# A change to a kernel

A Trainium2 kernel in raw Bass. Each change is traced through the code before it is run; then its result is given, and at the end why.

## The inputs

From the reference program:

~~~python
kernel_name = 'mk_adaln_d1_jaxref_r8_59bf88'
~~~

The reference program's inputs, by name, type and shape:

~~~text
L0_attn_x: float32 [8, 256, 256]
L0_attn_w_qkv: float32 [6144, 256]
L0_attn_w_out: float32 [256, 2048]
L0_ffn_gate_w: float32 [8, 256]
L0_ffn_w1: float32 [8, 512, 256]
L0_ffn_w2: float32 [8, 256, 512]
L0_ffn_w3: float32 [8, 512, 256]
L0_c: float32 [8, 256]
L0_wmod: float32 [256, 1536]
~~~

## The kernel

This version passes the check below. Parts that the changes do not touch are left out, as marked.

~~~python
from contextlib import ExitStack
import concourse.bass as bass
from concourse import mybir
F32 = mybir.dt.float32
F16 = mybir.dt.float16
I32 = mybir.dt.int32
ALU = mybir.AluOpType
ACT = mybir.ActivationFunctionType
AX = mybir.AxisListType
P = 128
B, S, D = 8, 256, 256
H, DH = 16, 128
E, F = 8, 512
T = B * S
NT = T // P
TT = S // P
KT = D // P
NMOD = 6
EPS = 1e-5
GATE_FLOOR = 0.25
W_UP = 64.0
V_UP = 16.0
P_UP = 256.0
O_UP = 16.0
PASSES = ((0, 0), (0, 1), (1, 0))
HQ = 4
NG = H // HQ
FT = F // P
FW = 2 * KT * F + FT * D
FPART = FW // NG
NB = 2 * T // P + E - 1
XR = E * T
G_UP = 16.0
FAR = 3.0e38
JITTER = 0.02
M16_AT, EXP_AT, ROUTE_OPS, TABLE_OPS = 13, 14, 26, 24
CHAIN = {"first": 0, "second": 7, "both": 12, "kept": 15, "weights": 17, "rows": 22}
LATE = ["gate", "add", "statistics", "moments", "normalise", "shift", "transpose", "logits",
        "first", "second", "both", "kept", "weights", "rows", "scatter 0", "scatter 1"]
PREP = ["normalise", "transpose", "modulate", "low half"]
TABLE = 24 + E * NT + 2 * NB * E
WCOLS = H * 3 * KT * DH
WALL = WCOLS + H * D
NCH = 16
CH = WALL // NCH
STAGES = 4
SOON = 3
# ... lines 48 to 52 left out
def build(nc, x, c, wmod, rope, wall, gate_w, fw, table, out, mscr, wscr, xrows, yrows):
    with ExitStack() as ctx:
        def sb(name, shape, dt=F32):
            return ctx.enter_context(nc.sbuf_tensor(name, shape, dt))
        def bank(name):
            return ctx.enter_context(nc.psum_tensor(name, [P, 512], F32))
        def sem(name):
            return ctx.enter_context(nc.semaphore(name))
# ... lines 61 to 70 left out
        xs = sb("xs", [P, NT, D])
        stage = sb("stage", [P, STAGES, CH])
# ... lines 73 to 79 left out
        g_abs = sb("g_abs", [B, 2 * D])
        m_row = sb("m_row", [B, 4, D])
        mB = sb("mB", [P, 4, D])
        held = sb("held", [P, 1])
        zeros = sb("zeros", [P, 512])
        stats = sb("stats", [P, NT, 6])
        mv = sb("mv", [P, NT, 2])
        rstd = sb("rstd", [P, NT])
        half_neg = sb("half_neg", [P, NT])
        z = sb("z", [P, TT, D])
        hmod = sb("hmod", [P, KT, S])
        h2 = sb("h2", [P, TT, D])
        h2T = sb("h2T", [P, KT, S])
        gw_sb = sb("gw_sb", [P, KT * E])
        ident = sb("ident", [P, P])
        qkc = sb("qkc", [P, 2, 512])
        rot = sb("rot", [P, 2, 512])
# ... lines 97 to 104 left out
        table_sb = sb("table_sb", [P, TABLE])
        tri16 = sb("tri16", [P, P], F16)
        ones16 = sb("ones16", [P, P], F16)
        lg = sb("lg", [P, 2, TT, E])
        hit = sb("hit", [P, TT, E])
        best = sb("best", [P, TT])
        top = sb("top", [P, 2, TT])
        sel = sb("sel", [P, 2, NT, E])
        absl = sb("absl", [P, 2, TT, E])
        diff = sb("diff", [P, 2, TT, E])
        keep = sb("keep", [P, 2, TT, E])
        ediff = sb("ediff", [P, 2, TT, E])
        psum_ = sb("psum_", [P, 2, TT])
        wts = sb("wts", [P, 2, NT])
        m16 = sb("m16", [P, TT, E], F16)
        base = sb("base", [P, E])
        row = sb("row", [P, TT, E])
        srow = sb("srow", [P, 2, TT, E])
        slot = sb("slot", [P, 2, NT])
        slot_i = sb("slot_i", [P, 2, TT], I32)
        cnt = sb("cnt", [P, E])
        over = sb("over", [P, E, NT])
        ends = sb("ends", [P, 2, E])
        shift = sb("shift", [P, E])
        moved = sb("moved", [P, 2 * NT, E])
        ypos = sb("ypos", [P, 2, NT])
        ypos_i = sb("ypos_i", [P, 2, NT], I32)
        bcmp = sb("bcmp", [P, NB, E])
        bexp = sb("bexp", [P, NB])
        brow = sb("brow", [P, NB])
        btab = sb("btab", [P, 2, NB], I32)
        xg = sb("xg", [P, 2, D])
        xT = sb("xT", [P, 2, 2, KT, P], F16)
        th = sb("th", [P, F])
        ua = sb("ua", [P, F])
        gg = sb("gg", [P, F])
        gT = sb("gT", [P, 2, FT, P], F16)
        y_sb = sb("y_sb", [P, 2, D])
        yg = stage[:, 0:2, :].rearrange("p a (j n) -> p (a j) n", n=D) \
            .rearrange("p (r j) n -> p r j n", j=2)
        gbB = stage[:, 2:4, :].rearrange("p a (j n) -> p (a j) n", n=D)
        t_first = table_sb[:, 0:TT * E].rearrange("p (t e) -> p t e", e=E)
        t_base = table_sb[:, 16:24]
        t_thr = table_sb[:, 24:24 + E * NT].rearrange("p (e k) -> p e k", k=NT)
        o = 24 + E * NT
        t_blk = table_sb[:, o:o + NB * E].rearrange("p (k e) -> p k e", e=E)
        t_exp = table_sb[:, o + NB * E:o + 2 * NB * E].rearrange("p (k e) -> p k e", e=E)
        b_qk, b_v, b_t, b_pt, b_s, b_pv, b_acc, b_ln = (
            bank(n) for n in ("b_qk", "b_v", "b_t", "b_pt", "b_s", "b_pv", "b_acc", "b_ln"))
        b_a = (b_qk, b_v)
        x_in, x_rest_in, small_in, w_in = sem("x_in"), sem("x_rest_in"), sem("small_in"), [sem(f"w_in{i}") for i in range(STAGES)]
# ... lines 156 to 175 left out
        scattered, bt, btab_done = sem("scattered"), sem("bt"), sem("btab_done")
        xg_in = [sem(f"xg_in{i}") for i in range(2)]
        y_st = [sem(f"y_st{i}") for i in range(2)]
        xt_mm, a_mm, gt_mm, b_mm, y_mm = (sem(n) for n in ("xt_mm", "a_mm", "gt_mm", "b_mm", "y_mm"))
        x_hi, tanhed, g_hi, y_out = (sem(n) for n in ("x_hi", "tanhed", "g_hi", "y_out"))
        x_lo, u_done, g_lo, gg_done = (sem(n) for n in ("x_lo", "u_done", "g_lo", "gg_done"))
        yg_in = [sem(f"yg_in{i}") for i in range(4)]
        gb_in, fin, fin_done, stored = sem("gb_in"), sem("fin"), sem("fin_done"), sem("stored")
        block = ctx.enter_context(nc.Block())
        def batch_steps(n, step, late, prep, first=None):
            for g in range(NG):
                for j in range(HQ):
                    if first:
                        first(g * HQ + j)
                    step(n * H + (g * HQ + j), j, n, g * HQ + j, g)
                    if late:
                        late(n - 1, LATE[g * HQ + j])
                    if prep and g * HQ + j < len(PREP):
                        prep(n + 1, PREP[g * HQ + j])
        def run_heads(step, late, prep, first, eng):
            for piece in PREP:
                prep(0, piece)
            for i in range(-HQ, 0):
                first(i)
                step(i, i % HQ, 0, i, 0)
            batch_steps(0, step, None, prep, first)
            with eng.Fori(1, B - 1) as n:
                batch_steps(n, step, late, prep)
            batch_steps(B - 1, step, late, None)
            for piece in ["project"] + LATE:
                late(B - 1, piece)
# ... lines 207 to 221 left out
        def wait(eng, s, value):
            if not (isinstance(value, int) and value <= 0):
                eng.wait_ge(s, value)
        def all_blocks(step, eng):
            for k in range(-2, 2):
                step(k, k % 2, (k - k % 2) // 2)
            with eng.Fori(1, (NB - 5) // 2) as r:
                for j in range(2):
                    step(r * 2 + j, j, r)
            for k in range((NB - 5) // 2 * 2, NB):
                step(k, k % 2, k // 2)
        def has(k, ahead):
            return not isinstance(k, int) or 0 <= k + ahead < NB
        @block.sync
        def _(sp):
            xt = x.rearrange("(t p) n -> p t n", p=P)
            sp.dma_start(xs[:, 0:TT, :], xt[:, 0:TT, :]).then_inc(x_in, 16)
            for k in range(STAGES):
                sp.dma_start(stage[:, k, :], wall[:, k * CH:(k + 1) * CH]).then_inc(w_in[k], 16)
            sp.dma_start(xs[:, TT:NT, :], xt[:, TT:NT, :]).then_inc(x_rest_in, 16)
            for k in range(STAGES, NCH):
                sp.wait_ge(w_lo, k + 1 - STAGES)
                sp.dma_start(stage[:, k % STAGES, :], wall[:, k * CH:(k + 1) * CH]) \
                    .then_inc(w_in[k % STAGES], 16)
                if k == NCH // 2:
                    sp.wait_ge(g_done, 3)
                    sp.dma_start(mscr, m_row[:, :, :].rearrange("b k n -> b (k n)")).then_inc(g_out, 16)
            sp.wait_ge(w_lo, NCH - STAGES + 1)
            sp.dma_start(stage[:, 0, 0:FPART], fw[0, :, 0:FPART]).then_inc(fw_in, 16)
            sp.wait_ge(g_out, 16)
            sp.dma_start(mB[:, :, :], mscr[0:1, :].partition_broadcast(P)).then_inc(m_in, 16)
            def part_out(b, g):
                sp.wait_ge(fw_lo, b * NG + (g + 1))
                dst = wscr[b, :, :, g * FPART:(g + 1) * FPART] if isinstance(b, int) else \
                    wscr[bass.ds(b, 1), :, :, g * FPART:(g + 1) * FPART].squeeze(0)
                sp.dma_start(dst, split16[:, :, :]).then_inc(fw_out, 16)
            def part_in(b, g):
                src = fw[b, :, g * FPART:(g + 1) * FPART] if isinstance(b, int) else \
                    fw[bass.ds(b, 1), :, g * FPART:(g + 1) * FPART].squeeze(0)
                sp.dma_start(stage[:, 0, 0:FPART], src).then_inc(fw_in, 16)
            def next_part(b, g):
                part_out(b, g)
                if isinstance(g, int) and g + 1 < NG:
                    part_in(b, g + 1)
                elif not isinstance(b, int):
                    part_in(b + 1, 0)
            next_part(0, 0)
            next_part(0, 1)
            with sp.Fori(1, B) as b:
                next_part(b - 1, 2)
                next_part(b - 1, 3)
                next_part(b, 0)
                next_part(b, 1)
                sp.wait_ge(h2_done, b * 2)
                sp.dma_start(mB[:, :, :], mscr[bass.ds(b, 1), :].partition_broadcast(P)).then_inc(m_in, 16)
            next_part(B - 1, 2)
            next_part(B - 1, 3)
            sp.wait_ge(fw_out, 16 * B * NG)
            sp.wait_ge(v_mm, B * H)
            sp.wait_ge(qk_mm, B * H)
            for e in range(E):
                if e * 2 * FW + 2 * FW > cuts[2]:
                    sp.wait_ge(o_mm, B)
                sp.dma_start(arena[:, e * 2 * FW:(e + 1) * 2 * FW],
                             wscr[e].rearrange("p a n -> p (a n)")).then_inc(w_ffn, 16)
                sp.wait_ge(w_ffn, 16 * (e + 1))
            sp.dma_start(gbB, mscr[:, D:2 * D].unsqueeze(0).partition_broadcast(P)).then_inc(gb_in, 16)
            for b in range(B):
                sp.wait_ge(fin_done, (b + 1) * TT)
                sp.dma_start(out[b].rearrange("(t p) n -> p t n", p=P), xs[:, b * TT:(b + 1) * TT, :]) \
                    .then_inc(stored, 16)
            sp.wait_ge(stored, 16 * B)
        @block.gpsimd
        def _(pool):
            pool.memset(ident[:, :], 0.0).then_inc(consts, 1)
            pool.memset(tri16[:, :], 1.0).then_inc(consts, 1)
            pool.memset(half_neg[:, :], -0.5).then_inc(consts, 1)
            pool.memset(zeros[:, :], 0.0).then_inc(consts, 1)
            pool.memset(ones16[:, :], 1.0).then_inc(consts, 1)
            pool.wait_ge(consts, 5)
            pool.affine_select(out=ident[:, :], in_=ident[:, :], compare_op=ALU.not_equal, fill=1.0,
                               base=0, pattern=[[-1, P]], channel_multiplier=1).then_inc(consts, 1)
            pool.affine_select(out=tri16[:, :], in_=tri16[:, :], compare_op=ALU.is_gt, fill=0.0,
                               base=0, pattern=[[1, P]], channel_multiplier=-1).then_inc(consts, 1)
            pool.wait_ge(ln_mv, TT + 1)
            pool.tensor_tensor(rstd[:, 0:TT], mv[:, 0:TT, 1], half_neg[:, 0:TT], ALU.pow).then_inc(ln_rstd, 1)
            pool.wait_ge(rope_in, 16)
            def first(i):
                if i == 0:
                    pool.wait_ge(ln_mv, NT + 2)
                    pool.tensor_tensor(rstd[:, TT:NT], mv[:, TT:NT, 1], half_neg[:, TT:NT], ALU.pow) \
                        .then_inc(ln_rstd, 1)
                if i // 4 == 1:
                    q, n = i % 4, XR // P * D // 4
                    xflat = xrows.rearrange("(p r) n -> p (r n)", p=P)
                    pool.dma_start(xflat[:, q * n:(q + 1) * n].rearrange("p (r n) -> p r n", n=512),
                                   zeros[:, :].unsqueeze(1).to_broadcast([P, n // 512, 512])) \
                        .then_inc(scattered, 16)
            def prep(b, piece):
                if piece == "low half":
                    pool.wait_ge(ln_mod, b * KT + KT)
                    pool.tensor_tensor(hT[:, 1, bass.ds(b, 1), :, :].squeeze(1), hmod[:, :, :],
                                       hT[:, 0, bass.ds(b, 1), :, :].squeeze(1), ALU.subtract) \
                        .then_inc(ln_lo, 1)
# ... lines 326 to 340 left out
            def late(b, piece):
                if piece == "moments":
                    pool.wait_ge(l2_mv, (b + 1) * (TT + 1))
                    pool.tensor_tensor(rstd[:, 0:TT], mv[:, 0:TT, 1], half_neg[:, 0:TT], ALU.pow) \
                        .then_inc(l2_rstd, 1)
                if piece == "normalise":
                    pool.wait_ge(scattered, (b + 1) * 64)
                    pool.wait_ge(l2_z, (b + 1) * TT)
                    pool.wait_ge(m_in, (b + 1) * 16)
                    pool.tensor_tensor(h2[:, :, :], z[:, :, :], mB[:, 2:3, :].to_broadcast([P, TT, D]),
                                       ALU.mult).then_inc(h2_done, 1)
                if piece == "shift":
                    pool.wait_ge(h2_done, b * 2 + 1)
                    pool.tensor_tensor(h2[:, :, :], h2[:, :, :], mB[:, 3:4, :].to_broadcast([P, TT, D]),
                                       ALU.add).then_inc(h2_done, 1)
                if piece == "scatter 0":
                    pool.wait_ge(rt, (b + 1) * ROUTE_OPS)
                    pool.tensor_tensor(held[:, :], half_neg[:, 0:1], half_neg[:, 1:2], ALU.mult)
                if piece in ("scatter 0", "scatter 1"):
                    q = int(piece[-1])
                    for t in range(TT):
                        pool.indirect_dma_start(
                            xrows, bass.IndirectOffsetOnAxis(ap=slot_i[:, q, t:t + 1], axis=0),
                            h2[:, t, :], None).then_inc(scattered, 16)
            run_heads(step, late, prep, first, pool)
            def put(k, j, r):
                if has(k, 0):
                    pool.wait_ge(y_out, k + 1)
                    pool.dma_start(yrows[bass.ds(k * P, P), :], y_sb[:, j, :]).then_inc(y_st[j], 16)
            all_blocks(put, pool)
            for j in range(2):
                pool.wait_ge(y_st[j], 16 * ((NB + 1 - j) // 2))
            pool.wait_ge(bt, TABLE_OPS)
            def gather(t, k):
                for q in range(2):
                    pool.indirect_dma_start(
                        yg[:, k, q, :], None, yrows,
                        bass.IndirectOffsetOnAxis(ap=ypos_i[:, q, t:t + 1], axis=0)) \
                        .then_inc(yg_in[k], 16)
            for k in range(4):
                gather(k, k)
            for t in range(4, NT):
                pool.wait_ge(fin_done, t - 3)
                gather(t, t % 4)
        @block.scalar
        def _(act):
            act.dma_start(c_sb[:, :], c).then_inc(c_in, 16)
            act.dma_start(wmod_sb, wmod).then_inc(wmod_in, 16)
            act.dma_start(rope_sb[:, :, :], rope).then_inc(rope_in, 16)
            act.dma_start(gw_sb[:, :], gate_w).then_inc(small_in, 16)
            act.dma_start(table_sb[:, :], table).then_inc(small_in, 16)
            act.wait_ge(c_in, 16)
            act.activation(c_tanh[:, :], c_sb[:, :], ACT.Tanh, scale=0.5).then_inc(c_t, 1)
            def first(i):
                for n in chunks_before(i):
                    act.wait_ge(w_in[n % STAGES], n // STAGES * 16 + 16)
                    act.activation(weights_chunk(0, n), stage[:, n % STAGES, :], ACT.Copy, scale=W_UP) \
                        .then_inc(w_hi, 1)
            def prep(b, piece):
                if piece == "transpose":
                    act.wait_ge(mod_done, 2)
                    act.wait_ge(ln_t, b + 1)
                    for kt in range(KT):
                        act.activation(hT[:, 0, bass.ds(b, 1), kt, :].squeeze(1), b_ln[:, kt * S:(kt + 1) * S],
                                       ACT.Identity, bias=modT[:, kt, bass.ds(b, 1)],
                                       scale=modT[:, KT + kt, bass.ds(b, 1)]).then_inc(ln_hi, 1)
# ... lines 407 to 444 left out
            def late(b, piece):
# ... lines 446 to 449 left out
                if piece == "kept":
                    act.wait_ge(rt, b * ROUTE_OPS + EXP_AT)
                    act.activation(ediff[:, :, :, :], diff[:, :, :, :], ACT.Exp).then_inc(rt_exp, 1)
            run_heads(step, late, prep, first, act)
            act.wait_ge(btab_done, 1)
            act.wait_ge(scattered, (B + 1) * 64)
            def get(k, slot):
                start = act.value_load(btab[0:1, 1, bass.ds(k, 1)], min_val=0, max_val=XR - P)
                act.dma_start(xg[:, slot, :], xrows[bass.ds(start, P), :]).then_inc(xg_in[slot], 16)
            get(0, 0)
            get(1, 1)
            def ffn(k, j, r):
                if has(k, 2):
                    act.wait_ge(xt_mm, k + 3)
                    wait(act, b_mm, k + 1)
                    act.activation(xT[:, j, 0, :, :], b_t[:, 0:D].rearrange("p (k s) -> p k s", k=KT),
                                   ACT.Copy).then_inc(x_hi, 1)
                if has(k, 4):
                    get(k + 4, j)
                if has(k, 0):
                    act.wait_ge(gt_mm, k + 1)
                    wait(act, y_mm, k)
                    act.activation(gT[:, 0, :, :], b_pt[:, :].rearrange("p (k s) -> p k s", k=FT), ACT.Copy,
                                   scale=G_UP / (2 * W_UP * W_UP)).then_inc(g_hi, 1)
# ... lines 474 to 478 left out
                if has(k, 0):
                    act.wait_ge(y_mm, k + 1)
                    wait(act, y_st[j], r * 16)
                    act.activation(y_sb[:, j, :], b_pv[:, 0:D], ACT.Copy).then_inc(y_out, 1)
            all_blocks(ffn, act)
        @block.vector
        def _(dve):
            def low_half(out, full, scale, hi):
                return dve.scalar_tensor_tensor(out=out, in0=full, scalar=scale, in1=hi,
                                                op0=ALU.mult, op1=ALU.subtract)
# ... lines 489 to 533 left out
            def first(i):
# ... lines 535 to 538 left out
                if i == -2:
# ... lines 540 to 549 left out
                    dve.scalar_tensor_tensor(out=m_row[:, 0:2, :], in0=g_sign[:, :].rearrange("b (k n) -> b k n", k=2),
                                             scalar=-unit, in1=g_abs[:, :].rearrange("b (k n) -> b k n", k=2),
                                             op0=ALU.add, op1=ALU.mult).then_inc(g_done, 1)
                    dve.tensor_scalar(m_row[:, 2, :], b_pv[0:B, 0:D], 1.0, None, ALU.add).then_inc(g_done, 1)
                    dve.tensor_copy(m_row[:, 3, :], b_pv[0:B, D:2 * D]).then_inc(g_done, 1)
                if i == -1:
                    dve.wait_ge(small_in, 32)
                    dve.tensor_copy(base[:, :], t_base)
                    dve.wait_ge(x_rest_in, 16)
                    statistics(TT, NT)
# ... lines 560 to 599 left out
            def late(b, piece):
                tiles = bass.ds(b * TT, TT)
                done = [CHAIN.get(piece, 0)]
                def link(ins):
                    done[0] += 1
                    ins.then_inc(rt, 1)
                    dve.wait_ge(rt, b * ROUTE_OPS + done[0])
# ... lines 607 to 631 left out
                                          ALU.subtract, ALU.mult).then_inc(l2_z, 1)
                if piece == "first":
                    dve.wait_ge(logit_mm, b + 1)
                    link(dve.tensor_copy(lg[:, 0, :, :], b_ln[:, 0:TT * E].rearrange("p (t e) -> p t e", e=E)))
                if piece in ("first", "second"):
                    q = ("first", "second").index(piece)
                    link(dve.tensor_reduce(top[:, q, :], lg[:, q, :, :], AX.X, ALU.max))
                    link(dve.tensor_tensor(hit[:, :, :], lg[:, q, :, :],
                                           top[:, q, :].unsqueeze(2).to_broadcast([P, TT, E]), ALU.is_equal))
                    link(dve.tensor_tensor(hit[:, :, :], hit[:, :, :], t_first, ALU.mult))
                    link(dve.tensor_reduce(best[:, :], hit[:, :, :], AX.X, ALU.max))
                    link(dve.tensor_tensor(sel[:, q, tiles, :], hit[:, :, :],
                                           best[:, :].unsqueeze(2).to_broadcast([P, TT, E]), ALU.is_equal))
                if piece == "first":
                    link(dve.scalar_tensor_tensor(out=lg[:, 1, :, :], in0=sel[:, 0, tiles, :], scalar=-FAR,
                                                  in1=lg[:, 0, :, :], op0=ALU.mult, op1=ALU.add))
                topb = top[:, :, :].unsqueeze(3).to_broadcast([P, 2, TT, E])
                if piece == "both":
                    link(dve.tensor_tensor(m16[:, :, :], sel[:, 0, tiles, :], sel[:, 1, tiles, :], ALU.add))
                    assert done[0] == M16_AT
                    link(dve.tensor_tensor(diff[:, :, :, :], lg[:, :, :, :], topb, ALU.subtract))
                    assert done[0] == EXP_AT
# ... lines 654 to 668 left out
                    link(dve.tensor_tensor(base[:, :], base[:, :], ranks[:, TT, :], ALU.add))
                if piece == "rows":
                    for q in range(2):
                        link(dve.tensor_tensor(srow[:, q, :, :], sel[:, q, tiles, :], row[:, :, :], ALU.mult))
                    link(dve.tensor_reduce(slot[:, :, tiles], srow[:, :, :, :], AX.X, ALU.add))
                    link(dve.tensor_scalar(slot_i[:, :, :], slot[:, :, tiles], 1.0, None, ALU.mult))
                    assert done[0] == ROUTE_OPS
            run_heads(step, late, prep, first, dve)
            steps = [0]
            def link(ins):
                steps[0] += 1
                ins.then_inc(bt, 1)
                dve.wait_ge(bt, steps[0])
            def over_blocks(v):
                return v.unsqueeze(1).to_broadcast([P, NB, E])
            link(dve.tensor_tensor(cnt[:, :], base[:, :], t_base, ALU.subtract))
            link(dve.tensor_tensor(over[:, :, :], cnt[:, :].unsqueeze(2).to_broadcast([P, E, NT]), t_thr,
                                   ALU.is_gt))
            link(dve.tensor_reduce(cnt[:, :], over[:, :, :], AX.X, ALU.add))
# ... lines 688 to 702 left out
            link(dve.tensor_reduce(brow[:, :], bcmp[:, :, :], AX.X, ALU.add))
            link(dve.scalar_tensor_tensor(out=brow[:, :], in0=t_blk[:, :, 0], scalar=float(P), in1=brow[:, :],
                                          op0=ALU.mult, op1=ALU.subtract))
            link(dve.tensor_scalar(btab[:, 1, :], brow[:, :], float(XR - P), None, ALU.min))
            dve.tensor_copy(btab[:, 0, :], bexp[:, :]).then_inc(btab_done, 1)
            link(dve.tensor_tensor(moved[:, :, :], sel[:, :, :, :].rearrange("p a t e -> p (a t) e"),
                                   shift[:, :].unsqueeze(1).to_broadcast([P, 2 * NT, E]), ALU.mult))
            link(dve.tensor_reduce(ypos[:, :, :].rearrange("p a t -> p (a t)"), moved[:, :, :], AX.X, ALU.add))
            link(dve.tensor_tensor(ypos[:, :, :], ypos[:, :, :], slot[:, :, :], ALU.add))
            link(dve.tensor_copy(ypos_i[:, :, :], ypos[:, :, :]))
            assert steps[0] == TABLE_OPS
            def ffn(k, j, r):
                if has(k, 2):
                    dve.wait_ge(x_hi, k + 3)
                    low_half(xT[:, j, 1, :, :], b_t[:, 0:D].rearrange("p (k s) -> p k s", k=KT), 1.0,
                             xT[:, j, 0, :, :]).then_inc(x_lo, 1)
                if has(k, 0):
                    dve.wait_ge(g_hi, k + 1)
                    low_half(gT[:, 1, :, :], b_pt[:, :].rearrange("p (k s) -> p k s", k=FT),
                             G_UP / (2 * W_UP * W_UP), gT[:, 0, :, :]).then_inc(g_lo, 1)
                if has(k, 1):
# ... lines 724 to 729 left out
                    dve.wait_ge(b_mm, k + 2)
                    dve.tensor_tensor(gg[:, :], ua[:, :], b_s[:, :], ALU.mult).then_inc(gg_done, 1)
            all_blocks(ffn, dve)
            dve.wait_ge(gb_in, 16)
            with dve.Fori(0, NT // 4) as r:
                for k in range(4):
                    t = r * 4 + k
                    tile = bass.ds(t, 1)
                    dve.wait_ge(yg_in[k], r * 32 + 32)
                    dve.tensor_scalar(yg[:, k, 0, :], yg[:, k, 0, :], wts[:, 0, tile], None, ALU.mult) \
                        .then_inc(fin, 1)
                    dve.wait_ge(fin, r * 12 + (3 * k + 1))
                    dve.scalar_tensor_tensor(out=yg[:, k, 0, :], in0=yg[:, k, 1, :], scalar=wts[:, 1, tile],
                                             in1=yg[:, k, 0, :], op0=ALU.mult, op1=ALU.add).then_inc(fin, 1)
                    dve.wait_ge(fin, r * 12 + (3 * k + 2))
                    dve.tensor_tensor(yg[:, k, 0, :], yg[:, k, 0, :],
                                      gbB[:, bass.ds(r * 2 + k // 2, 1), :].squeeze(1), ALU.mult).then_inc(fin, 1)
                    dve.wait_ge(fin, r * 12 + (3 * k + 3))
                    dve.tensor_tensor(xs[:, tile, :].squeeze(1), xs[:, tile, :].squeeze(1), yg[:, k, 0, :],
                                      ALU.add).then_inc(fin_done, 1)
        @block.tensor
        def _(pe):
            pe.wait_ge(c_s, 2)
# ... lines 753 to 759 left out
            def first(i):
# ... lines 761 to 766 left out
                                              stop=(kt == KT - 1))
                    m.then_inc(g_mm, 1)
                if i == 0:
                    pe.wait_ge(small_in, 32)
                if i <= HQ:
                    heads = -(-(i + HQ + 1) * 3 * KT * DH // CH)
                    pe.wait_ge(w_lo, heads if i < 1 else WCOLS // CH + 1 if i < HQ else NCH)
            def prep(b, piece):
                if piece == "transpose":
                    pe.wait_ge(ln_z, b * TT + TT)
                    for kt in range(KT):
                        for t in range(TT):
                            m = pe.transpose(b_ln[:, kt * S + t * P:kt * S + (t + 1) * P],
                                             hmod[:, t, kt * P:(kt + 1) * P], ident[:, :])
                    m.then_inc(ln_t, 1)
# ... lines 782 to 922 left out
def kernel(**inputs):
# ... lines 924 to 946 left out
    w2 = a["L0_ffn_w2"].reshape(E, D, FT, P).transpose(0, 3, 2, 1).reshape(E, P, FT * D)
    fw = np.concatenate([w1, w3, w2], axis=2)
    e, blk = np.arange(E), np.arange(NB)
    table = np.concatenate([np.tile(E - e, TT), e * T, np.tile(P * np.arange(NT), E),
                            np.repeat(blk, E), np.tile(e, NB)]).astype(np.float32)
    table = np.tile(table, (P, 1))
    assert table.shape == (P, TABLE)
    data = {"in_x": x, "in_c": c, "in_wmod": wmod, "in_rope": rope, "in_wall": wall,
            "in_gate_w": gate_w, "in_fw": fw, "in_table": table}
    data = {k: np.ascontiguousarray(t) for k, t in data.items()}
    nc = bacc.Bacc("TRN2", target_bir_lowering=False, num_devices=1)
    aps = [nc.dram_tensor(k, t.shape, F32, kind="ExternalInput").ap() for k, t in data.items()]
    out = nc.dram_tensor("out_x", (B, S, D), F32, kind="ExternalOutput").ap()
    scratch = [nc.dram_tensor(k, shape, dt, kind="Internal").ap() for k, shape, dt in (
        ("mod_rows", (B, 4 * D), F32), ("ffn_halves", (E, P, 2, FW), F16),
        ("expert_rows", (XR, D), F32), ("result_rows", (NB * P, D), F32))]
    build(nc, *aps, out, *scratch)
    r = run(nc, [data], core_ids=[0])
    return r.results[0]["out_x"]
~~~

## The check

Each version is built for the chip and then run in the instruction-level simulator with its race detector on. The run must end, and the outputs must be finite and agree with the reference within bounds. A version can fail by a data race, a semaphore race, a deadlock, NaN or inf, wrong values, a read of memory that it has not written, or a refusal by the build. The simulator fills memory that was never written with NaN and refuses most reads of bytes that still belong to an earlier tile. The race detector takes semaphore waits and drains, with what follows from them, as order. Queue order serves between TensorE's matmuls and transposes, except in the row-tile case below; on another engine it does not order a compute instruction's write after an earlier compute instruction's read, whatever the distance. It also counts as data races, when nothing orders them, two engines on one PSUM bank and 32-partition quadrant, reads included; two matmuls from different row tiles of one tiling mode into one bank and quadrant; and two Pool instructions in which different Q7 cores both read or both write the same 16 partitions, the cores being counted from each operand's start partition. A wait on an engine's compute instruction covers its earlier compute instructions. Most reads of SBUF or PSUM bytes last written under another tensor's name are refused, padding included.

## Change 1, to the kernel above

~~~diff
--- before.py
+++ after.py
@@ -29,16 +29,18 @@
 FW = 2 * KT * F + FT * D
 FPART = FW // NG
 NB = 2 * T // P + E - 1
-XR = E * T
+XS = T + P
+XW = D + 2
 G_UP = 16.0
 FAR = 3.0e38
 JITTER = 0.02
-M16_AT, EXP_AT, ROUTE_OPS, TABLE_OPS = 13, 14, 26, 24
+M16_AT, EXP_AT, ROUTE_OPS, TABLE_OPS = 13, 14, 26, 21
 CHAIN = {"first": 0, "second": 7, "both": 12, "kept": 15, "weights": 17, "rows": 22}
 LATE = ["gate", "add", "statistics", "moments", "normalise", "shift", "transpose", "logits",
         "first", "second", "both", "kept", "weights", "rows", "scatter 0", "scatter 1"]
 PREP = ["normalise", "transpose", "modulate", "low half"]
-TABLE = 24 + E * NT + 2 * NB * E
+TABLE = 24 + E * NT + 2 * NB * E + NT + NB
+YR = 2 * (T + 1)
 WCOLS = H * 3 * KT * DH
 WALL = WCOLS + H * D
 NCH = 16
@@ -80,15 +82,15 @@
         g_abs = sb("g_abs", [B, 2 * D])
         m_row = sb("m_row", [B, 4, D])
         mB = sb("mB", [P, 4, D])
-        held = sb("held", [P, 1])
-        zeros = sb("zeros", [P, 512])
+        held = sb("held", [P, 2])
+        zeros = sb("zeros", [P, XW])
         stats = sb("stats", [P, NT, 6])
         mv = sb("mv", [P, NT, 2])
         rstd = sb("rstd", [P, NT])
         half_neg = sb("half_neg", [P, NT])
         z = sb("z", [P, TT, D])
         hmod = sb("hmod", [P, KT, S])
-        h2 = sb("h2", [P, TT, D])
+        h2 = sb("h2", [P, TT, XW])
         h2T = sb("h2T", [P, KT, S])
         gw_sb = sb("gw_sb", [P, KT * E])
         ident = sb("ident", [P, P])
@@ -107,9 +109,9 @@
         ones16 = sb("ones16", [P, P], F16)
         lg = sb("lg", [P, 2, TT, E])
         hit = sb("hit", [P, TT, E])
-        best = sb("best", [P, TT])
+        second = sb("second", [P, TT])
         top = sb("top", [P, 2, TT])
-        sel = sb("sel", [P, 2, NT, E])
+        sel = sb("sel", [P, 2, TT, E])
         absl = sb("absl", [P, 2, TT, E])
         diff = sb("diff", [P, 2, TT, E])
         keep = sb("keep", [P, 2, TT, E])
@@ -120,28 +122,31 @@
         base = sb("base", [P, E])
         row = sb("row", [P, TT, E])
         srow = sb("srow", [P, 2, TT, E])
-        slot = sb("slot", [P, 2, NT])
+        slot = sb("slot", [P, 2, TT])
         slot_i = sb("slot_i", [P, 2, TT], I32)
         cnt = sb("cnt", [P, E])
         over = sb("over", [P, E, NT])
         ends = sb("ends", [P, 2, E])
         shift = sb("shift", [P, E])
-        moved = sb("moved", [P, 2 * NT, E])
-        ypos = sb("ypos", [P, 2, NT])
-        ypos_i = sb("ypos_i", [P, 2, NT], I32)
+        free_i = sb("free_i", [P, E], I32)
         bcmp = sb("bcmp", [P, NB, E])
         bexp = sb("bexp", [P, NB])
         brow = sb("brow", [P, NB])
+        bfirst = sb("bfirst", [P, NB])
+        code = sb("code", [P, NB])
+        spare = sb("spare", [P, 2])
+        code_i = sb("code_i", [P, 2], I32)
         btab = sb("btab", [P, 2, NB], I32)
-        xg = sb("xg", [P, 2, D])
+        xg = sb("xg", [P, 2, XW])
         xT = sb("xT", [P, 2, 2, KT, P], F16)
         th = sb("th", [P, F])
         ua = sb("ua", [P, F])
         gg = sb("gg", [P, F])
         gT = sb("gT", [P, 2, FT, P], F16)
         y_sb = sb("y_sb", [P, 2, D])
-        yg = stage[:, 0:2, :].rearrange("p a (j n) -> p (a j) n", n=D) \
-            .rearrange("p (r j) n -> p r j n", j=2)
+        yg = [t.rearrange("p (q t n) -> p q t n", q=2, t=TT) for t in (
+            stage[:, 0, :], stage[:, 1, :], qkc[:, :, :].rearrange("p a n -> p (a n)"),
+            rot[:, :, :].rearrange("p a n -> p (a n)"))]
         gbB = stage[:, 2:4, :].rearrange("p a (j n) -> p (a j) n", n=D)
         t_first = table_sb[:, 0:TT * E].rearrange("p (t e) -> p t e", e=E)
         t_base = table_sb[:, 16:24]
@@ -149,6 +154,8 @@
         o = 24 + E * NT
         t_blk = table_sb[:, o:o + NB * E].rearrange("p (k e) -> p k e", e=E)
         t_exp = table_sb[:, o + NB * E:o + 2 * NB * E].rearrange("p (k e) -> p k e", e=E)
+        t_token = table_sb[:, o + 2 * NB * E:TABLE - NB]
+        t_spare = table_sb[:, TABLE - NB:TABLE]
         b_qk, b_v, b_t, b_pt, b_s, b_pv, b_acc, b_ln = (
             bank(n) for n in ("b_qk", "b_v", "b_t", "b_pt", "b_s", "b_pv", "b_acc", "b_ln"))
         b_a = (b_qk, b_v)
@@ -179,8 +186,12 @@
         xt_mm, a_mm, gt_mm, b_mm, y_mm = (sem(n) for n in ("xt_mm", "a_mm", "gt_mm", "b_mm", "y_mm"))
         x_hi, tanhed, g_hi, y_out = (sem(n) for n in ("x_hi", "tanhed", "g_hi", "y_out"))
         x_lo, u_done, g_lo, gg_done = (sem(n) for n in ("x_lo", "u_done", "g_lo", "gg_done"))
+        tails, tails_zero, coding, coded, code_out, held_done = (
+            sem(n) for n in ("tails", "tails_zero", "coding", "coded", "code_out", "held_done"))
         yg_in = [sem(f"yg_in{i}") for i in range(4)]
-        gb_in, fin, fin_done, stored = sem("gb_in"), sem("fin"), sem("fin_done"), sem("stored")
+        gb_in, stored = sem("gb_in"), sem("stored")
+        fin_first, fin_both, fin_gated, fin_done = (
+            sem(n) for n in ("fin_first", "fin_both", "fin_gated", "fin_done"))
         block = ctx.enter_context(nc.Block())
         def batch_steps(n, step, late, prep, first=None):
             for g in range(NG):
@@ -286,10 +297,21 @@
                              wscr[e].rearrange("p a n -> p (a n)")).then_inc(w_ffn, 16)
                 sp.wait_ge(w_ffn, 16 * (e + 1))
             sp.dma_start(gbB, mscr[:, D:2 * D].unsqueeze(0).partition_broadcast(P)).then_inc(gb_in, 16)
+            for j in range(2):
+                sp.wait_ge(y_st[j], 16 * ((NB + 1 - j) // 2))
+            results = yrows[0:YR].rearrange("(q r) n -> r q n", q=2)
+            def fetch(b):
+                for t in range(TT):
+                    row = 1 + b * S + t * P
+                    sp.dma_start(yg[b % 4][:, :, t, :], results[row:row + P]).then_inc(yg_in[b % 4], 16)
+            for b in range(4):
+                fetch(b)
             for b in range(B):
-                sp.wait_ge(fin_done, (b + 1) * TT)
+                sp.wait_ge(fin_done, b + 1)
                 sp.dma_start(out[b].rearrange("(t p) n -> p t n", p=P), xs[:, b * TT:(b + 1) * TT, :]) \
                     .then_inc(stored, 16)
+                if b + 4 < B:
+                    fetch(b + 4)
             sp.wait_ge(stored, 16 * B)
         @block.gpsimd
         def _(pool):
@@ -298,6 +320,7 @@
             pool.memset(half_neg[:, :], -0.5).then_inc(consts, 1)
             pool.memset(zeros[:, :], 0.0).then_inc(consts, 1)
             pool.memset(ones16[:, :], 1.0).then_inc(consts, 1)
+            pool.dma_start(table_sb[:, :], table).then_inc(scattered, 16)
             pool.wait_ge(consts, 5)
             pool.affine_select(out=ident[:, :], in_=ident[:, :], compare_op=ALU.not_equal, fill=1.0,
                                base=0, pattern=[[-1, P]], channel_multiplier=1).then_inc(consts, 1)
@@ -311,12 +334,6 @@
                     pool.wait_ge(ln_mv, NT + 2)
                     pool.tensor_tensor(rstd[:, TT:NT], mv[:, TT:NT, 1], half_neg[:, TT:NT], ALU.pow) \
                         .then_inc(ln_rstd, 1)
-                if i // 4 == 1:
-                    q, n = i % 4, XR // P * D // 4
-                    xflat = xrows.rearrange("(p r) n -> p (r n)", p=P)
-                    pool.dma_start(xflat[:, q * n:(q + 1) * n].rearrange("p (r n) -> p r n", n=512),
-                                   zeros[:, :].unsqueeze(1).to_broadcast([P, n // 512, 512])) \
-                        .then_inc(scattered, 16)
             def prep(b, piece):
                 if piece == "low half":
                     pool.wait_ge(ln_mod, b * KT + KT)
@@ -344,18 +361,18 @@
                     pool.tensor_tensor(rstd[:, 0:TT], mv[:, 0:TT, 1], half_neg[:, 0:TT], ALU.pow) \
                         .then_inc(l2_rstd, 1)
                 if piece == "normalise":
-                    pool.wait_ge(scattered, (b + 1) * 64)
+                    pool.wait_ge(scattered, b * 64 + 16)
                     pool.wait_ge(l2_z, (b + 1) * TT)
                     pool.wait_ge(m_in, (b + 1) * 16)
-                    pool.tensor_tensor(h2[:, :, :], z[:, :, :], mB[:, 2:3, :].to_broadcast([P, TT, D]),
+                    pool.tensor_tensor(h2[:, :, 0:D], z[:, :, :], mB[:, 2:3, :].to_broadcast([P, TT, D]),
                                        ALU.mult).then_inc(h2_done, 1)
                 if piece == "shift":
                     pool.wait_ge(h2_done, b * 2 + 1)
-                    pool.tensor_tensor(h2[:, :, :], h2[:, :, :], mB[:, 3:4, :].to_broadcast([P, TT, D]),
+                    pool.tensor_tensor(h2[:, :, 0:D], h2[:, :, 0:D], mB[:, 3:4, :].to_broadcast([P, TT, D]),
                                        ALU.add).then_inc(h2_done, 1)
                 if piece == "scatter 0":
                     pool.wait_ge(rt, (b + 1) * ROUTE_OPS)
-                    pool.tensor_tensor(held[:, :], half_neg[:, 0:1], half_neg[:, 1:2], ALU.mult)
+                    pool.tensor_tensor(held[:, 0:1], half_neg[:, 0:1], half_neg[:, 1:2], ALU.mult)
                 if piece in ("scatter 0", "scatter 1"):
                     q = int(piece[-1])
                     for t in range(TT):
@@ -365,30 +382,27 @@
             run_heads(step, late, prep, first, pool)
             def put(k, j, r):
                 if has(k, 0):
+                    wait(pool, held_done, k)
                     pool.wait_ge(y_out, k + 1)
-                    pool.dma_start(yrows[bass.ds(k * P, P), :], y_sb[:, j, :]).then_inc(y_st[j], 16)
+                    pool.wait_ge(code_out, k + 1)
+                    pool.tensor_tensor(held[:, 1:2], half_neg[:, 0:1], half_neg[:, 1:2], ALU.mult) \
+                        .then_inc(held_done, 1)
+                    pool.indirect_dma_start(
+                        yrows, bass.IndirectOffsetOnAxis(ap=code_i[:, j:j + 1], axis=0),
+                        y_sb[:, j, :], None).then_inc(y_st[j], 16)
             all_blocks(put, pool)
-            for j in range(2):
-                pool.wait_ge(y_st[j], 16 * ((NB + 1 - j) // 2))
-            pool.wait_ge(bt, TABLE_OPS)
-            def gather(t, k):
-                for q in range(2):
-                    pool.indirect_dma_start(
-                        yg[:, k, q, :], None, yrows,
-                        bass.IndirectOffsetOnAxis(ap=ypos_i[:, q, t:t + 1], axis=0)) \
-                        .then_inc(yg_in[k], 16)
-            for k in range(4):
-                gather(k, k)
-            for t in range(4, NT):
-                pool.wait_ge(fin_done, t - 3)
-                gather(t, t % 4)
+            for b in range(B):
+                y = yg[b % 4][:, 1, :, :]
+                pool.wait_ge(gb_in, 16)
+                pool.wait_ge(fin_both, (b + 1) * TT)
+                pool.tensor_tensor(y, y, gbB[:, b:b + 1, :].to_broadcast([P, TT, D]), ALU.mult) \
+                    .then_inc(fin_gated, 1)
         @block.scalar
         def _(act):
             act.dma_start(c_sb[:, :], c).then_inc(c_in, 16)
             act.dma_start(wmod_sb, wmod).then_inc(wmod_in, 16)
             act.dma_start(rope_sb[:, :, :], rope).then_inc(rope_in, 16)
             act.dma_start(gw_sb[:, :], gate_w).then_inc(small_in, 16)
-            act.dma_start(table_sb[:, :], table).then_inc(small_in, 16)
             act.wait_ge(c_in, 16)
             act.activation(c_tanh[:, :], c_sb[:, :], ACT.Tanh, scale=0.5).then_inc(c_t, 1)
             def first(i):
@@ -451,10 +465,15 @@
                     act.wait_ge(rt, b * ROUTE_OPS + EXP_AT)
                     act.activation(ediff[:, :, :, :], diff[:, :, :, :], ACT.Exp).then_inc(rt_exp, 1)
             run_heads(step, late, prep, first, act)
+            act.wait_ge(tails, 1)
+            for e in range(E):
+                row = act.value_load(free_i[0:1, e:e + 1], min_val=e * XS, max_val=e * XS + T)
+                act.dma_start(xrows[bass.ds(row, P), :], zeros[:, :]).then_inc(tails_zero, 16)
             act.wait_ge(btab_done, 1)
-            act.wait_ge(scattered, (B + 1) * 64)
+            act.wait_ge(scattered, B * 64 + 16)
+            act.wait_ge(tails_zero, 16 * E)
             def get(k, slot):
-                start = act.value_load(btab[0:1, 1, bass.ds(k, 1)], min_val=0, max_val=XR - P)
+                start = act.value_load(btab[0:1, 1, bass.ds(k, 1)], min_val=0, max_val=E * XS - P)
                 act.dma_start(xg[:, slot, :], xrows[bass.ds(start, P), :]).then_inc(xg_in[slot], 16)
             get(0, 0)
             get(1, 1)
@@ -465,6 +484,7 @@
                     act.activation(xT[:, j, 0, :, :], b_t[:, 0:D].rearrange("p (k s) -> p k s", k=KT),
                                    ACT.Copy).then_inc(x_hi, 1)
                 if has(k, 4):
+                    act.wait_ge(coded, k + 3)
                     get(k + 4, j)
                 if has(k, 0):
                     act.wait_ge(gt_mm, k + 1)
@@ -481,6 +501,10 @@
                     wait(act, y_st[j], r * 16)
                     act.activation(y_sb[:, j, :], b_pv[:, 0:D], ACT.Copy).then_inc(y_out, 1)
             all_blocks(ffn, act)
+            for t in range(NT):
+                b, y = t // TT, yg[t // TT % 4][:, 0, t % TT, :]
+                act.wait_ge(yg_in[b % 4], (b // 4 + 1) * TT * 16)
+                act.activation(y, y, ACT.Copy, scale=wts[:, 0, t:t + 1]).then_inc(fin_first, 1)
         @block.vector
         def _(dve):
             def low_half(out, full, scale, hi):
@@ -553,7 +577,7 @@
                     dve.tensor_scalar(m_row[:, 2, :], b_pv[0:B, 0:D], 1.0, None, ALU.add).then_inc(g_done, 1)
                     dve.tensor_copy(m_row[:, 3, :], b_pv[0:B, D:2 * D]).then_inc(g_done, 1)
                 if i == -1:
-                    dve.wait_ge(small_in, 32)
+                    dve.wait_ge(scattered, 16)
                     dve.tensor_copy(base[:, :], t_base)
                     dve.wait_ge(x_rest_in, 16)
                     statistics(TT, NT)
@@ -632,22 +656,24 @@
                                           ALU.subtract, ALU.mult).then_inc(l2_z, 1)
                 if piece == "first":
                     dve.wait_ge(logit_mm, b + 1)
+                    dve.tensor_scalar(h2[:, :, D], t_token[:, tiles], 1.0, None, ALU.mult)
                     link(dve.tensor_copy(lg[:, 0, :, :], b_ln[:, 0:TT * E].rearrange("p (t e) -> p t e", e=E)))
                 if piece in ("first", "second"):
                     q = ("first", "second").index(piece)
+                    best = (h2[:, :, D + 1], second[:, :])[q]
                     link(dve.tensor_reduce(top[:, q, :], lg[:, q, :, :], AX.X, ALU.max))
                     link(dve.tensor_tensor(hit[:, :, :], lg[:, q, :, :],
                                            top[:, q, :].unsqueeze(2).to_broadcast([P, TT, E]), ALU.is_equal))
                     link(dve.tensor_tensor(hit[:, :, :], hit[:, :, :], t_first, ALU.mult))
-                    link(dve.tensor_reduce(best[:, :], hit[:, :, :], AX.X, ALU.max))
-                    link(dve.tensor_tensor(sel[:, q, tiles, :], hit[:, :, :],
-                                           best[:, :].unsqueeze(2).to_broadcast([P, TT, E]), ALU.is_equal))
+                    link(dve.tensor_reduce(best, hit[:, :, :], AX.X, ALU.max))
+                    link(dve.tensor_tensor(sel[:, q, :, :], hit[:, :, :],
+                                           best.unsqueeze(2).to_broadcast([P, TT, E]), ALU.is_equal))
                 if piece == "first":
-                    link(dve.scalar_tensor_tensor(out=lg[:, 1, :, :], in0=sel[:, 0, tiles, :], scalar=-FAR,
+                    link(dve.scalar_tensor_tensor(out=lg[:, 1, :, :], in0=sel[:, 0, :, :], scalar=-FAR,
                                                   in1=lg[:, 0, :, :], op0=ALU.mult, op1=ALU.add))
                 topb = top[:, :, :].unsqueeze(3).to_broadcast([P, 2, TT, E])
                 if piece == "both":
-                    link(dve.tensor_tensor(m16[:, :, :], sel[:, 0, tiles, :], sel[:, 1, tiles, :], ALU.add))
+                    link(dve.tensor_tensor(m16[:, :, :], sel[:, 0, :, :], sel[:, 1, :, :], ALU.add))
                     assert done[0] == M16_AT
                     link(dve.tensor_tensor(diff[:, :, :, :], lg[:, :, :, :], topb, ALU.subtract))
                     assert done[0] == EXP_AT
@@ -669,9 +695,9 @@
                     link(dve.tensor_tensor(base[:, :], base[:, :], ranks[:, TT, :], ALU.add))
                 if piece == "rows":
                     for q in range(2):
-                        link(dve.tensor_tensor(srow[:, q, :, :], sel[:, q, tiles, :], row[:, :, :], ALU.mult))
-                    link(dve.tensor_reduce(slot[:, :, tiles], srow[:, :, :, :], AX.X, ALU.add))
-                    link(dve.tensor_scalar(slot_i[:, :, :], slot[:, :, tiles], 1.0, None, ALU.mult))
+                        link(dve.tensor_tensor(srow[:, q, :, :], sel[:, q, :, :], row[:, :, :], ALU.mult))
+                    link(dve.tensor_reduce(slot[:, :, :], srow[:, :, :, :], AX.X, ALU.add))
+                    link(dve.tensor_scalar(slot_i[:, :, :], slot[:, :, :], 1.0, None, ALU.mult))
                     assert done[0] == ROUTE_OPS
             run_heads(step, late, prep, first, dve)
             steps = [0]
@@ -681,6 +707,7 @@
                 dve.wait_ge(bt, steps[0])
             def over_blocks(v):
                 return v.unsqueeze(1).to_broadcast([P, NB, E])
+            dve.tensor_copy(free_i[:, :], base[:, :]).then_inc(tails, 1)
             link(dve.tensor_tensor(cnt[:, :], base[:, :], t_base, ALU.subtract))
             link(dve.tensor_tensor(over[:, :, :], cnt[:, :].unsqueeze(2).to_broadcast([P, E, NT]), t_thr,
                                    ALU.is_gt))
@@ -703,20 +730,31 @@
             link(dve.tensor_reduce(brow[:, :], bcmp[:, :, :], AX.X, ALU.add))
             link(dve.scalar_tensor_tensor(out=brow[:, :], in0=t_blk[:, :, 0], scalar=float(P), in1=brow[:, :],
                                           op0=ALU.mult, op1=ALU.subtract))
-            link(dve.tensor_scalar(btab[:, 1, :], brow[:, :], float(XR - P), None, ALU.min))
+            link(dve.tensor_scalar(btab[:, 1, :], brow[:, :], base[:, E - 1:E], None, ALU.min))
+            link(dve.tensor_scalar(bfirst[:, :], bexp[:, :], -1.0, float(E), ALU.mult, ALU.add))
             dve.tensor_copy(btab[:, 0, :], bexp[:, :]).then_inc(btab_done, 1)
-            link(dve.tensor_tensor(moved[:, :, :], sel[:, :, :, :].rearrange("p a t e -> p (a t) e"),
-                                   shift[:, :].unsqueeze(1).to_broadcast([P, 2 * NT, E]), ALU.mult))
-            link(dve.tensor_reduce(ypos[:, :, :].rearrange("p a t -> p (a t)"), moved[:, :, :], AX.X, ALU.add))
-            link(dve.tensor_tensor(ypos[:, :, :], ypos[:, :, :], slot[:, :, :], ALU.add))
-            link(dve.tensor_copy(ypos_i[:, :, :], ypos[:, :, :]))
             assert steps[0] == TABLE_OPS
             def ffn(k, j, r):
                 if has(k, 2):
+                    col = bass.ds(k + 2, 1)
+                    dve.wait_ge(xg_in[j], r * 16 + 32)
+                    dve.tensor_scalar(code[:, col], xg[:, j, D + 1:D + 2], bfirst[:, col], T + 1.0,
+                                      ALU.not_equal, ALU.mult).then_inc(coding, 1)
+                    dve.scalar_tensor_tensor(out=spare[:, j:j + 1], in0=xg[:, j, D:D + 1], scalar=0.0,
+                                             in1=t_spare[:, col], op0=ALU.is_equal, op1=ALU.mult) \
+                        .then_inc(coding, 1)
+                    dve.wait_ge(coding, k * 2 + 6)
+                    dve.scalar_tensor_tensor(out=code[:, col], in0=code[:, col], scalar=xg[:, j, D:D + 1],
+                                             in1=spare[:, j:j + 1], op0=ALU.add, op1=ALU.add) \
+                        .then_inc(coded, 1)
                     dve.wait_ge(x_hi, k + 3)
                     low_half(xT[:, j, 1, :, :], b_t[:, 0:D].rearrange("p (k s) -> p k s", k=KT), 1.0,
                              xT[:, j, 0, :, :]).then_inc(x_lo, 1)
                 if has(k, 0):
+                    dve.wait_ge(coded, k + 1)
+                    wait(dve, y_st[j], r * 16)
+                    dve.tensor_scalar(code_i[:, j:j + 1], code[:, bass.ds(k, 1)], 1.0, None, ALU.mult) \
+                        .then_inc(code_out, 1)
                     dve.wait_ge(g_hi, k + 1)
                     low_half(gT[:, 1, :, :], b_pt[:, :].rearrange("p (k s) -> p k s", k=FT),
                              G_UP / (2 * W_UP * W_UP), gT[:, 0, :, :]).then_inc(g_lo, 1)
@@ -730,23 +768,20 @@
                     dve.wait_ge(b_mm, k + 2)
                     dve.tensor_tensor(gg[:, :], ua[:, :], b_s[:, :], ALU.mult).then_inc(gg_done, 1)
             all_blocks(ffn, dve)
-            dve.wait_ge(gb_in, 16)
-            with dve.Fori(0, NT // 4) as r:
-                for k in range(4):
-                    t = r * 4 + k
-                    tile = bass.ds(t, 1)
-                    dve.wait_ge(yg_in[k], r * 32 + 32)
-                    dve.tensor_scalar(yg[:, k, 0, :], yg[:, k, 0, :], wts[:, 0, tile], None, ALU.mult) \
-                        .then_inc(fin, 1)
-                    dve.wait_ge(fin, r * 12 + (3 * k + 1))
-                    dve.scalar_tensor_tensor(out=yg[:, k, 0, :], in0=yg[:, k, 1, :], scalar=wts[:, 1, tile],
-                                             in1=yg[:, k, 0, :], op0=ALU.mult, op1=ALU.add).then_inc(fin, 1)
-                    dve.wait_ge(fin, r * 12 + (3 * k + 2))
-                    dve.tensor_tensor(yg[:, k, 0, :], yg[:, k, 0, :],
-                                      gbB[:, bass.ds(r * 2 + k // 2, 1), :].squeeze(1), ALU.mult).then_inc(fin, 1)
-                    dve.wait_ge(fin, r * 12 + (3 * k + 3))
-                    dve.tensor_tensor(xs[:, tile, :].squeeze(1), xs[:, tile, :].squeeze(1), yg[:, k, 0, :],
-                                      ALU.add).then_inc(fin_done, 1)
+            def add_result(b):
+                rows = xs[:, b * TT:(b + 1) * TT, :]
+                dve.wait_ge(fin_gated, b + 1)
+                dve.tensor_tensor(rows, rows, yg[b % 4][:, 1, :, :], ALU.add).then_inc(fin_done, 1)
+            for b in range(B):
+                for t in range(TT):
+                    y = yg[b % 4][:, :, t, :]
+                    tile = b * TT + t
+                    dve.wait_ge(fin_first, tile + 1)
+                    dve.scalar_tensor_tensor(out=y[:, 1, :], in0=y[:, 1, :], scalar=wts[:, 1, tile:tile + 1],
+                                             in1=y[:, 0, :], op0=ALU.mult, op1=ALU.add).then_inc(fin_both, 1)
+                if b > 0:
+                    add_result(b - 1)
+            add_result(B - 1)
         @block.tensor
         def _(pe):
             pe.wait_ge(c_s, 2)
@@ -767,7 +802,7 @@
                                               stop=(kt == KT - 1))
                     m.then_inc(g_mm, 1)
                 if i == 0:
-                    pe.wait_ge(small_in, 32)
+                    pe.wait_ge(small_in, 16)
                 if i <= HQ:
                     heads = -(-(i + HQ + 1) * 3 * KT * DH // CH)
                     pe.wait_ge(w_lo, heads if i < 1 else WCOLS // CH + 1 if i < HQ else NCH)
@@ -947,9 +982,11 @@
     w2 = a["L0_ffn_w2"].reshape(E, D, FT, P).transpose(0, 3, 2, 1).reshape(E, P, FT * D)
     fw = np.concatenate([w1, w3, w2], axis=2)
     e, blk = np.arange(E), np.arange(NB)
-    table = np.concatenate([np.tile(E - e, TT), e * T, np.tile(P * np.arange(NT), E),
+    table = np.concatenate([np.tile(E - e, TT), e * XS, np.tile(P * np.arange(NT), E),
                             np.repeat(blk, E), np.tile(e, NB)]).astype(np.float32)
-    table = np.tile(table, (P, 1))
+    token = np.arange(T, dtype=np.float32).reshape(NT, P).T + 1
+    spare = np.arange(NB * P, dtype=np.float32).reshape(NB, P).T + YR - (T + 1)
+    table = np.concatenate([np.tile(table, (P, 1)), token, spare], axis=1)
     assert table.shape == (P, TABLE)
     data = {"in_x": x, "in_c": c, "in_wmod": wmod, "in_rope": rope, "in_wall": wall,
             "in_gate_w": gate_w, "in_fw": fw, "in_table": table}
@@ -959,7 +996,7 @@
     out = nc.dram_tensor("out_x", (B, S, D), F32, kind="ExternalOutput").ap()
     scratch = [nc.dram_tensor(k, shape, dt, kind="Internal").ap() for k, shape, dt in (
         ("mod_rows", (B, 4 * D), F32), ("ffn_halves", (E, P, 2, FW), F16),
-        ("expert_rows", (XR, D), F32), ("result_rows", (NB * P, D), F32))]
+        ("expert_rows", (E * XS, XW), F32), ("result_rows", (YR + NB * P, D), F32))]
     build(nc, *aps, out, *scratch)
     r = run(nc, [data], core_ids=[0])
     return r.results[0]["out_x"]
~~~

### Trace

1. The diff, in order.
   - Constants: `XS = T + P` = 2176, `XW = D + 2` = 258, `TABLE_OPS` 24 to 21, `TABLE` widened by NT + NB, `YR` = 4098.
   - SBUF: `held`, `zeros`, `h2`, `xg`, `sel`, `slot` resized; `best`, `moved`, `ypos`, `ypos_i` go; `second`, `free_i`, `bfirst`, `code`, `spare`, `code_i` come. `yg` becomes four views over `stage`, `qkc`, `rot`.
   - Semaphores: `tails` to `held_done` added; `fin` split into `fin_first`, `fin_both`, `fin_gated`.
   - SP: result fetches. Pool: table load counted on `scattered`, zero fill removed, `put` scatters, gate multiply.
   - Scalar: tail zeroing, `coded` wait, final scaling. Vector: token and choice columns in `h2`, per-batch `sel`, codes, new ending. PE: `small_in` 16. Host: table and scratch shapes.

2. Table. 24 + 128 + 624 + 16 + 39 = 831 columns. `o` = 152, so `t_token` is 776:792 (16 columns) and `t_spare` 792:831 (39). The host concatenates 776 + 16 + 39, matching. First Vector read is `base` from `t_base`, after `dve.wait_ge(scattered, 16)`. Could a scatter meet that 16 early? Every scatter waits on `rt`, which Vector raises after this point. `small_in` now has one DMA, and both printed waits on it were changed.

3. `scattered` totals. Table gives 16; each batch gives 2 x TT = 4 scatters, 64. Normalise waits 16 at b=0, 80 at b=1, 464 at b=7; Scalar waits 528 at the end. Each is the full sum issued so far, so no partial DMA count can stand in for another.

4. `h2` columns. Is the write `h2[:, :, D]` ordered after the previous batch's scatter reads? Vector waits `logit_mm` b+1, which needs the new `h2` from Pool, and Pool had waited `b * 64 + 16`; the chain closes it. Column D+1 gets `best` for q=0 only; q=1 goes to `second`, so the first choice survives. Pool writes 0:D only. Scatter waits `rt` (b+1)*26, which covers the unlinked token write too, as a wait on an engine's compute instruction covers its earlier compute instructions.

5. `sel` and `slot` per batch. The printed readers are Vector links, each followed by a wait on `rt`, so next-batch rewrites are ordered. `slot_i` is held back by the chain of step 4. The "kept" and "weights" pieces are partly left out; they are unchanged.

6. `xrows` no longer zeroed whole: does any block read unwritten rows? Expert e fills e*2176 up to its `base`. Scalar writes 128 zero rows from there, at most e*2176 + 2048 + 128 = (e+1)*2176, in bounds. A real block begins below `base` and ends within 128 rows past it. A trailing block is cut by `base[:, E - 1:E]` to exactly the zeroed rows; the largest start is 7*2176 + 2048 = 17280 = `E * XS - P`. This needs `bexp` at most 7 in trailing blocks. Those lines are left out, but the old cut to `XR - P` fits a start that runs on in the last expert.

7. The zero DMAs are not ordered after the last scatters. Do they overlap? Scatter rows lie below each `base`, zero rows at or above it; disjoint. `get` waits for 528 and for `tails_zero` 128, all eight. `free_i` is signalled by `tails` after the last base link; `zeros` is 258 wide and fully memset.

8. TABLE_OPS: four links removed, `bfirst` added, 24 - 4 + 1 = 21. The `free_i` copy and `btab[:, 0, :]` copy are not links. The Pool wait on `bt` went with its gathers.

9. Codes. First choice: best = E - e equals `bfirst`, so code = token+1, 1..2048. Second: 2049 + that, 2050..4097. Padding: token 0 and best 0 differ from `bfirst` (at least 1), so 2049 + spare = 4098 + index, unique per block and row. The last is 4098 + 4991, inside YR + NB*P = 9090 rows. All below 2^24, exact in fp32. Each fetched row is written once; rows 0 and 2049 are never fetched (fetch covers 1..2048 of each half of 2049).

10. Vector code chain. k=-2: r=-1, wait `xg_in[0]` 16, `coding` 2. k=0: 32 and 6. k=36: r=18, 320 = 20 loads of slot 0. `spare[:, j]` is rewritten two blocks later; is its earlier read covered? Queue order does not serve here, but the intervening block's `coding` wait, at k*2+6, names instructions issued after that read, so it does. `code_i` waits `coded` k+1 for its source and `y_st[j]` r*16 for the earlier scatter: at k=2, 16; at k=38, 304, the 19 earlier even puts.

11. `xg` reload. `get(k + 4, j)` overwrites block k+2, after `xt_mm` k+3 and `coded` k+3: k=-2 gives 1, k=34 gives 37. Deadlock? Vector codes block k+2 at the start of its step k, before `x_hi` k+3, needing a load made two Scalar steps earlier. The previous Vector step ends on `b_mm` k+1, which Scalar step k also waits on first. No printed cycle.

12. `put`. `held_done` is skipped at k=0, 1 at k=1, 38 last, ordering the writes of `held[:, 1:2]`. Pool then waits `y_out` and `code_out` before the scatter. Vector's `y_st` wait for block k needs only put k-2, so there is no ring. Both operands of the held multiply are SBUF.

13. Ending. CH = 1024, equal to 2*TT*D, and `qkc`, `rot` each hold 1024, so all views fit. `gbB` keeps stages 2 and 3. SP fetches after `y_st` 320 and 304, so all results have landed and attention's use of `qkc`, `rot` is long past through `y_out`. Batch 0 waits `yg_in[0]` 32, batch 4 waits 64; fetch 4 follows `fin_done` 1, after Scalar's first wait. Shapes [128, 2, 256] agree.

14. Final chain: Scalar tile t, `fin_first` t+1; Vector, `fin_both`; Pool waits (b+1)*2 and `gb_in`; Vector adds after `fin_gated` b+1. With b=0, Vector does tiles 0 and 1, then 2 and 3, then add 0, which frees fetch 4. Last trip: `add_result(7)` gives `fin_done` 8. Could Scalar's Copy with a pointer scale be refused? The Trainium skill's ScalarE pages allow scale as a [128,1] pointer; they note special Copy operand handling without forbidding this. Pool touches SBUF only.

15. Space falls: `zeros`, `sel`, `moved`, `ypos` shrink by more than the new tiles add.

16. Weighing. No printed line fails. The riskiest new access is the block read of `xrows` beyond scattered rows, closed by the tail zeroing with `act.wait_ge(tails_zero, 16 * E)` and the cut to `base[:, E - 1:E]`. Residual doubt is in the hidden `bexp`/`shift` lines and the detector's view of indirect rows. The forecast is a pass.

Verdict before the run: it passes the check (chance of passing: 80 in 100).

### Result

The version passed the check.

## Why change 1 passed

A near version failed with a data race:

~~~text
RaceCondition: Single-core race (core 0)
WRITE(result_rows) without proper synchronization with prior op WRITE(result_rows) that updates y_st0 to 304, but this WRITE only waited on y_st0 >= 288. Both are SDMA packets (numbered per (queue, engine) ring, over the whole run, in the order their producers registered them): prior is packets on SWDGE queue 0 (qPoolDynamic) engines 7,8,9,10,11,12,13,14,15 (#69 on engine 0); current is packets on SWDGE queue 0 (qPoolDynamic) engines 0,1,2,3,4,5,6,7,8,9,10,11,12,13,14,15 (#70 on engine 0): the two DMAs spray these bytes over their engines differently (or the simulator does not know which engin [cut]
[cut]
~~~

From that version to this one:

~~~diff
--- before.py
+++ after.py
@@ -40,5 +40,6 @@
         "first", "second", "both", "kept", "weights", "rows", "scatter 0", "scatter 1"]
 PREP = ["normalise", "transpose", "modulate", "low half"]
-TABLE = 24 + E * NT + 2 * NB * E + NT
+TABLE = 24 + E * NT + 2 * NB * E + NT + NB
+YR = 2 * (T + 1)
 WCOLS = H * 3 * KT * DH
 WALL = WCOLS + H * D
@@ -134,4 +135,5 @@
         bfirst = sb("bfirst", [P, NB])
         code = sb("code", [P, NB])
+        spare = sb("spare", [P, 2])
         code_i = sb("code_i", [P, 2], I32)
         btab = sb("btab", [P, 2, NB], I32)
@@ -153,5 +155,6 @@
         t_blk = table_sb[:, o:o + NB * E].rearrange("p (k e) -> p k e", e=E)
         t_exp = table_sb[:, o + NB * E:o + 2 * NB * E].rearrange("p (k e) -> p k e", e=E)
-        t_token = table_sb[:, o + 2 * NB * E:TABLE]
+        t_token = table_sb[:, o + 2 * NB * E:TABLE - NB]
+        t_spare = table_sb[:, TABLE - NB:TABLE]
         b_qk, b_v, b_t, b_pt, b_s, b_pv, b_acc, b_ln = (
             bank(n) for n in ("b_qk", "b_v", "b_t", "b_pt", "b_s", "b_pv", "b_acc", "b_ln"))
@@ -297,5 +300,5 @@
             for j in range(2):
                 sp.wait_ge(y_st[j], 16 * ((NB + 1 - j) // 2))
-            results = yrows.rearrange("(q r) n -> r q n", q=2)
+            results = yrows[0:YR].rearrange("(q r) n -> r q n", q=2)
             def fetch(b):
                 for t in range(TT):
@@ -738,6 +741,11 @@
                     dve.tensor_scalar(code[:, col], xg[:, j, D + 1:D + 2], bfirst[:, col], T + 1.0,
                                       ALU.not_equal, ALU.mult).then_inc(coding, 1)
-                    dve.wait_ge(coding, k + 3)
-                    dve.tensor_tensor(code[:, col], code[:, col], xg[:, j, D:D + 1], ALU.add).then_inc(coded, 1)
+                    dve.scalar_tensor_tensor(out=spare[:, j:j + 1], in0=xg[:, j, D:D + 1], scalar=0.0,
+                                             in1=t_spare[:, col], op0=ALU.is_equal, op1=ALU.mult) \
+                        .then_inc(coding, 1)
+                    dve.wait_ge(coding, k * 2 + 6)
+                    dve.scalar_tensor_tensor(out=code[:, col], in0=code[:, col], scalar=xg[:, j, D:D + 1],
+                                             in1=spare[:, j:j + 1], op0=ALU.add, op1=ALU.add) \
+                        .then_inc(coded, 1)
                     dve.wait_ge(x_hi, k + 3)
                     low_half(xT[:, j, 1, :, :], b_t[:, 0:D].rearrange("p (k s) -> p k s", k=KT), 1.0,
@@ -978,5 +986,6 @@
                             np.repeat(blk, E), np.tile(e, NB)]).astype(np.float32)
     token = np.arange(T, dtype=np.float32).reshape(NT, P).T + 1
-    table = np.concatenate([np.tile(table, (P, 1)), token], axis=1)
+    spare = np.arange(NB * P, dtype=np.float32).reshape(NB, P).T + YR - (T + 1)
+    table = np.concatenate([np.tile(table, (P, 1)), token, spare], axis=1)
     assert table.shape == (P, TABLE)
     data = {"in_x": x, "in_c": c, "in_wmod": wmod, "in_rope": rope, "in_wall": wall,
@@ -988,5 +997,5 @@
     scratch = [nc.dram_tensor(k, shape, dt, kind="Internal").ap() for k, shape, dt in (
         ("mod_rows", (B, 4 * D), F32), ("ffn_halves", (E, P, 2, FW), F16),
-        ("expert_rows", (E * XS, XW), F32), ("result_rows", (2 * (T + 1), D), F32))]
+        ("expert_rows", (E * XS, XW), F32), ("result_rows", (YR + NB * P, D), F32))]
     build(nc, *aps, out, *scratch)
     r = run(nc, [data], core_ids=[0])
~~~

The easiest place to break is the padding in the new scatter by `code_i`. A padding row has token 0 and best 0, which differs from `bfirst`, so `T + 1.0` alone gives 2049 for every padding row of every block.

The protecting line is `in1=t_spare[:, col], op0=ALU.is_equal, op1=ALU.mult`. It adds 2049 + index only where the token is 0, so padding lands on 4098 + index, one row per block and partition, up to 9089 of `YR + NB * P` = 9090. Real codes are 1 to 2048 and 2050 to 4097, one per token and choice. No two puts share a row, so consecutive puts need no order.

The near version lacks `spare`, and its `result_rows` has only `2 * (T + 1)` rows. Its message shows two writes of `result_rows`: the prior raises `y_st0` to 304, the 19th even put, block 36. The current waited only for 288, so it is likely block 37's put, whose own slot wait is on `y_st[1]`. Real codes are unique, so row 2049, where all padding goes, is the only row that two puts of the near version can share.

The deciding rule comes from the message and the DMA skill page: two DMA writes of the same row are not ordered by sharing a queue or an engine, but only once the earlier one is known complete. Row 2049 is never fetched, so harm to the output in the near version is unlikely (its run failed on the race, and its output is not shown).

On a chip. No chip run of this version is shown, and a pass in the simulator leaves that open.

The trace in hindsight. The forecast was right. Step 9 decided it: padding goes to "4098 + index, unique per block and row", and the last row, 4098 + 4991 = 9089, lies inside 9090. Step 12's order of puts then suffices, since it never needs put k-1 to have landed.



Step 16 ranked the tail read of `xrows` as riskiest; the near run points instead to the scatter that step 9 had closed. The pass settles both doubts named there, the hidden `bexp` and `shift` lines and the detector's view of indirect rows, for the simulator only. Steps 4, 5, 6 and 13 rested partly on left-out lines.

To carry over. When a plain store becomes an indirect scatter with several puts in flight, work out the index of the padding rows too: rows shared between unordered DMAs race even if nobody reads them, so give each its own row or wait on the earlier put.
